# A change to a kernel

A Trainium2 kernel in raw Bass. Each change is traced through the code before it is run; then its result is given, and at the end why.

## The inputs

From the reference program:

~~~python
kernel_name = 'mk_decoder_postln_d1_seqx_r8_61fc00'
~~~

The reference program's inputs, by name, type and shape:

~~~text
x: float32 [4, 256, 256]
ctx_1024: float32 [4, 256, 128]
L0_attn_weight_qkv: float32 [3072, 256]
L0_attn_weight_proj: float32 [256, 2048]
L0_xattn_in_proj_w: float32 [256, 128]
L0_xattn_conv_w: float32 [256, 1, 4]
L0_xattn_conv_b: float32 [256]
L0_xattn_x_proj_w: float32 [40, 256]
L0_xattn_dt_proj_w: float32 [256, 8]
L0_xattn_dt_proj_b: float32 [256]
L0_xattn_A_log: float32 [256, 16]
L0_xattn_D: float32 [256]
L0_ffn_W_up: float32 [256, 256]
L0_ffn_W_down: float32 [256, 256]
L0_ffn_W_gate: float32 [8, 256]
L0_ffn_W_expert: float32 [256, 256]
~~~

## The kernel

This version passes the check below. Parts that the changes do not touch are left out, as marked.

~~~python
from contextlib import ExitStack
import concourse.bass as bass
from concourse import mybir
ALU = mybir.AluOpType
ACT = mybir.ActivationFunctionType
AX = mybir.AxisListType
F32 = mybir.dt.float32
F16 = mybir.dt.float16
BF16 = mybir.dt.bfloat16
I32 = mybir.dt.int32
P = 128
B, S, HID = 4, 256, 256
NH, NKV, D = 16, 4, 128
QPG = NH // NKV
GW = (QPG + 2) * D
NG = B * NKV
T = B * S
KT = HID // P
DM, NS, DC, DTR = 128, 16, 4, 8
DT = 256 // P
NE = 8
# ... lines 22 to 27 stand in the diff
Y_OUT = 1.0 / 256.0
MASKED = -3.0e38
SMALL = 0.01
def batch_group(i):
    return (i // NKV, i % NKV) if isinstance(i, int) else ((i >> 2) & 3, i & 3)
def decoder_kernel(nc, xT, x, wqkvT, wpT, ctxT, inT, conv_w, conv_b, xprojT, dtT, dt_b, A_log, D_skip,
                   upT, downT, gateT, expert, out):
    bc_rows = nc.dram_tensor("bc_rows", (2 * NS, T), F32, kind="Internal").ap()
    with ExitStack() as ctx:
        def sb(name, shape, dt=F32):
            return ctx.enter_context(nc.sbuf_tensor(name, shape, dt))
        def sem(name):
            return ctx.enter_context(nc.semaphore(name))
        xT_f = sb("xT_f", [P, KT, T])
        xT_hi = sb("xT_hi", [P, KT, T], F16)
# ... lines 43 to 49 left out
        resid = sb("resid", [P, B * KT, HID])
# ... lines 51 to 62 left out
        ident = sb("ident", [P, P])
# ... lines 64 to 68 left out
        cb = sb("cb", [P, DT])
        xp_w = sb("xp_w", [P, DT, DTR + 2 * NS])
        dt_w = sb("dt_w", [DTR, 2 * P])
        dtb = sb("dtb", [P, DT])
        a_mat = sb("a_mat", [P, DT, NS])
        d_col = sb("d_col", [P, DT])
        u = sb("u", [P, DT, T])
        dt = sb("dt", [P, DT, T])
        du = sb("du", [P, DT, T])
        y_acc = sb("y_acc", [P, DT, T])
        decay = sb("decay", [P, DT, T])
        drive = sb("drive", [P, DT, T])
        h_st = sb("h_st", [P, DT, B * (S + DC - 1)])
        b_row = sb("b_row", [P, T])
        c_row = sb("c_row", [P, 2, T])
# ... lines 84 to 96 stand in the diff
        top_s = sb("top_s", [P, 2 * B, 1])
        top_r = sb("top_r", [P, 2 * B, 1])
        rw = sb("rw", [P, 2 * B, 2])
        rw_sum = sb("rw_sum", [P, 2 * B, 1])
        ctx_sb = du[:, 0, :]
        x_pad = h_st[:].rearrange("p j (b l) -> p j b l", b=B)
        wq_flat = wqkv_f[:].rearrange("p k n -> p (k n)")
        z_silu = wq_flat[:, 0:2048].rearrange("p (t n) -> p t n", n=HID)
        gated = wq_flat[:, 2048:4096].rearrange("p (t n) -> p t n", n=HID)
        x2T = wq_flat[:, 4096:6144].rearrange("p (k t) -> p k t", k=KT)
        wp_flat = wp_f[:].rearrange("p h n -> p (h n)")
# ... lines 108 to 114 stand in the diff
        ps_pt = [bank[5], bank[6]]
        x_loaded, x_rest_loaded = sem("x_loaded"), sem("x_rest_loaded")
        wq0_loaded, wq1_loaded, wq_loaded = sem("wq0_loaded"), sem("wq1_loaded"), sem("wq_loaded")
        wp0_loaded, wp_loaded = sem("wp0_loaded"), sem("wp_loaded")
        ctx_loaded, cw_loaded, scanw_loaded, late_loaded = sem("ctx_loaded"), sem("cw_loaded"), sem("scanw_loaded"), sem("late_loaded")
        bc_stored, b_loaded, c_loaded, out_stored = sem("bc_stored"), sem("b_loaded"), sem("c_loaded"), sem("out_stored")
        pad_zeroed, consts, consts_b = sem("pad_zeroed"), sem("consts"), sem("consts_b")
        x_hi_done, x_lo_done, x_rest_lo = sem("x_hi_done"), sem("x_lo_done"), sem("x_rest_lo")
        wq_hi_done, wq_lo_done = sem("wq_hi_done"), sem("wq_lo_done")
        wp_hi_done, wp_lo_done = sem("wp_hi_done"), sem("wp_lo_done")
        in_done, pad_done, conv0_done, conv1_done, u_done = (sem("in_done"), sem("pad_done"), sem("conv0_done"),
                                                             sem("conv1_done"), sem("u_done"))
        xp_done, xdbl_done, dtp_done, dt_out = sem("xp_done"), sem("xdbl_done"), sem("dtp_done"), sem("dt_out")
        sp_exp, sp_ln, series0, a_exp, a_done = sem("sp_exp"), sem("sp_ln"), sem("series0"), sem("a_exp"), sem("a_done")
        series1, dt_log, dt_ready, du_done = sem("series1"), sem("dt_log"), sem("dt_ready"), sem("du_done")
        qk_ready, v_ready, qk_hi, qkv_out = sem("qk_ready"), sem("v_ready"), sem("qk_hi"), sem("qkv_out")
        scores_ready, max_done, exp_done = sem("scores_ready"), sem("max_done"), sem("exp_done")
        rsum_ready, probs_ready = sem("rsum_ready"), sem("probs_ready")
# ... lines 133 to 147 stand in the diff
        def loop(engine, start, end):
            return nc.Fori(start, end, engines=[engine], hint_back_edge=True)
        @block.sync
        def _(sp):
            xT_v = xT.rearrange("(k p) t -> p k t", p=P)
            wq_v = wqkvT.rearrange("(k p) n -> p k n", p=P)
            wp_v = wpT.rearrange("(h p) n -> p h n", p=P)
            sp.dma_start(ctx_sb, ctxT).then_inc(ctx_loaded, 16)
            sp.dma_start(in_w[:], inT).then_inc(ctx_loaded, 16)
            sp.dma_start(xT_f[:, :, 0:S], xT_v[:, :, 0:S]).then_inc(x_loaded, 16)
            sp.dma_start(wqkv_f[:, :, 0:GW], wq_v[:, :, 0:GW]).then_inc(wq0_loaded, 16)
            sp.dma_start(cw[:], conv_w.rearrange("(j p) k -> p j k", p=P)).then_inc(cw_loaded, 16)
            sp.dma_start(wqkv_f[:, :, GW:2 * GW], wq_v[:, :, GW:2 * GW]).then_inc(wq1_loaded, 16)
            sp.dma_start(wp_f[:, 0:QPG, :], wp_v[:, 0:QPG, :]).then_inc(wp0_loaded, 16)
            with nc.allow_non_contiguous_dma(reason="three short columns"):
                sp.dma_start(cb[:], conv_b.rearrange("(j p) -> p j", p=P)).then_inc(scanw_loaded, 16)
                sp.dma_start(dtb[:], dt_b.rearrange("(j p) -> p j", p=P)).then_inc(scanw_loaded, 16)
                sp.dma_start(d_col[:], D_skip.rearrange("(j p) -> p j", p=P)).then_inc(scanw_loaded, 16)
            sp.dma_start(xp_w[:], xprojT.rearrange("(j p) n -> p j n", p=P)).then_inc(scanw_loaded, 16)
            sp.dma_start(dt_w[:], dtT).then_inc(scanw_loaded, 16)
            sp.dma_start(a_mat[:], A_log.rearrange("(j p) n -> p j n", p=P)).then_inc(scanw_loaded, 16)
            sp.dma_start(wqkv_f[:, :, 2 * GW:], wq_v[:, :, 2 * GW:]).then_inc(wq_loaded, 16)
            sp.dma_start(wp_f[:, QPG:, :], wp_v[:, QPG:, :]).then_inc(wp_loaded, 16)
            sp.dma_start(xT_f[:, :, S:], xT_v[:, :, S:]).then_inc(x_rest_loaded, 16)
# ... lines 172 to 179 stand in the diff
            sp.dma_start(b_row[:], bc_rows[0:1, :].broadcast_to((P, T))).then_inc(b_loaded, 16)
            sp.dma_start(c_row[:, 0, :], bc_rows[NS:NS + 1, :].broadcast_to((P, T))).then_inc(c_loaded, 16)
            sp.wait_ge(c_loaded, 16)
            sp.dma_start(c_row[:, 1, :], bc_rows[NS + 1:NS + 2, :].broadcast_to((P, T))).then_inc(c_loaded, 16)
            with sp.Fori(1, NS - 2, 2) as n:
                for m in range(2):
                    sp.wait_ge(drive_ready, 2 * n + 2 * m)
                    sp.dma_start(b_row[:], bc_rows[bass.ds(n + m, 1), :].broadcast_to((P, T))).then_inc(b_loaded, 16)
                    sp.wait_ge(c_loaded, 16 * n + 16 * (m + 1))
                    sp.wait_ge(hc_ready, 2 * n + 2 * m)
                    sp.dma_start(c_row[:, m, :], bc_rows[bass.ds(n + (NS + 1 + m), 1), :].broadcast_to((P, T))
                                 ).then_inc(c_loaded, 16)
            sp.wait_ge(drive_ready, 2 * NS - 2)
# ... lines 193 to 199 stand in the diff
        def _(pe):
            def products(o, lhs, rhs, start=True, stop=True, skip=False):
                n = len(lhs)
                for k in range(n):
                    (lh, ll), (rh, rl) = lhs[k], rhs[k]
# ... lines 205 to 208 left out
            def wq(g, off):
                return [(wqkv_hi[:, k, bass.ds(g * GW + off, D)], wqkv_lo[:, k, bass.ds(g * GW + off, D)]) for k in range(KT)]
            def xt(at, n):
                return [(xT_hi[:, k, bass.ds(at, n)], xT_lo[:, k, bass.ds(at, n)]) for k in range(KT)]
# ... lines 213 to 217 left out
            def k_unit(i):
                b, g = batch_group(i)
                products(ps_qkv(i, 2)[:, 0:S], wq(g, QPG * D), xt(b * S, S)).then_inc(qk_ready, 1)
# ... lines 221 to 296 left out
            def step(i, last=False, at=lambda place: None):
                transposes(i, 0)
                pe.wait_ge(qkv_out, 4 * i + 4)
                transposes(i, 1)
                at("q01")
                if not last:
                    q_unit(i + 1, 0)
                pv(i, 0)
                pv(i, 1)
                at("pv1")
                transposes(i, 2)
                transposes(i, 3)
                if not last:
                    pe.wait_ge(qkv_out, 4 * i + 5)
                    at("q23")
                    q_unit(i + 1, 1)
                at("pr01")
                project(i, 0)
                at("k")
                if not last:
                    pe.wait_ge(qkv_out, 4 * i + 6)
                    k_unit(i + 1)
                pv(i, 2)
                pv(i, 3)
                at("pv3")
                if not last:
                    pe.wait_ge(qkv_out, 4 * i + 7)
                    pe.wait_ge(exp_done, 4 * i + 4)
                    scores(i + 1)
                    at("v")
                    v_unit(i + 1)
                at("pr23")
                project(i, 1)
                at("end")
            def in_step0(place):
                if place == "q01":
                    pe.wait_ge(wq_lo_done, 2)
                elif place == "pr01":
                    pe.wait_ge(wp_lo_done, 1)
                elif place == "v":
                    pe.wait_ge(pt_out, QPG)
# ... lines 338 to 341 left out
                elif place == "end":
                    pe.wait_ge(xdbl_done, 2)
            def in_step1(place):
                if place == "q01":
                    pe.wait_ge(wq_lo_done, 3)
                elif place == "pr01":
                    pe.wait_ge(wp_lo_done, 2)
                elif place == "k":
# ... lines 350 to 410 stand in the diff
                act.wait_ge(in_done, 2 * j + c + 1)
                act.activation(x_pad[:, j, 2 * c:2 * c + 2, DC - 1:],
                               bank[4 + 2 * j + c][:].rearrange("p (b l) -> p b l", b=2), ACT.Copy).then_inc(pad_done, 1)
            def wq_high(g):
                w = slice(g * GW, (g + 1) * GW)
                act.activation(wqkv_hi[:, :, w], wqkv_f[:, :, w], ACT.Copy, scale=W_SCALE).then_inc(wq_hi_done, 1)
            act.wait_ge(x_loaded, 16)
            act.activation(xT_hi[:, :, 0:S], xT_f[:, :, 0:S], ACT.Copy).then_inc(x_hi_done, 1)
# ... lines 419 to 426 left out
            def qk_high(i, unit):
                act.wait_ge(qk_ready, 3 * i + unit + 1)
                o, n = ((q_hi[:, 0:512], 512), (q_hi[:, 512:1024], 512), (k_hi[:], 256))[unit]
                act.activation(o, ps_qkv(i, unit)[:, 0:n], ACT.Copy, scale=QK_OUT).then_inc(qk_hi, 1)
# ... lines 431 to 450 left out
            def scan_decay(n, j):
                act.wait_ge(scan_done, 2 * n + j + 1)
                act.activation(decay[:, j, :].rearrange("p (b l) -> p b l", b=B)[:, :, 1:],
                               dt[:, j, :].rearrange("p (b l) -> p b l", b=B)[:, :, 1:], ACT.Exp,
                               scale=a_mat[:, j, bass.ds(n, 1)]).then_inc(decay_ready, 1)
# ... lines 456 to 461 left out
            def step(i, slot, last=False):
                pt_copy(i, 0)
                pt_copy(i, 1)
                if not last:
                    qk_high(i + 1, 0)
                o_high(i, 0)
                pt_copy(i, 2)
                pt_copy(i, 3)
                if not last:
                    slot("q23")
                    qk_high(i + 1, 1)
                slot("k")
                if not last:
                    qk_high(i + 1, 2)
                slot("o")
                o_high(i, 1)
                if not last:
                    for h in range(QPG):
                        exps(i + 1, h)
                slot("end")
            def in_step0(slot):
# ... lines 483 to 487 left out
                if slot == "o":
                    act.wait_ge(conv0_done, DC)
                    act.activation(u[:, 0, :], decay[:, 0, :], ACT.Silu, bias=cb[:, 0:1]).then_inc(u_done, 1)
                    act.wait_ge(conv1_done, 2 * DC - 1)
                    act.activation(u[:, 1, :], decay[:, 1, :], ACT.Silu, bias=cb[:, 1:2]).then_inc(u_done, 1)
                if slot == "end":
                    for c in range(2):
                        act.wait_ge(xp_done, c + 1)
                        act.activation(xdbl[:, c * 512:(c + 1) * 512], bank[5 + c][0:DTR + 2 * NS, :],
                                       ACT.Copy).then_inc(xdbl_done, 1)
            def dt_copy(j, c):
                act.wait_ge(dtp_done, 2 * j + c + 1)
                w = slice(c * 512, (c + 1) * 512)
                act.activation(decay[:, j, w], bank[5 + c][:], ACT.Abs, bias=dtb[:, j:j + 1])
                act.activation(du[:, j, w], bank[5 + c][:], ACT.Relu, bias=dtb[:, j:j + 1]).then_inc(dt_out, 1)
            def soft_exp(j):
                act.wait_ge(dt_out, 2 * j + 2)
                act.activation(decay[:, j, :], decay[:, j, :], ACT.Exp, scale=-1.0).then_inc(sp_exp, 1)
            def soft_log(j):
                act.wait_ge(sp_exp, j + 1)
                act.activation(dt[:, j, :], decay[:, j, :], ACT.Ln, bias=1.0).then_inc(sp_ln, 1)
            def in_step1(slot):
                if slot == "k":
# ... lines 511 to 521 stand in the diff
                    soft_log(1)
                    act.preload_act_table(ACT.Exp)
            def in_step3(slot):
                if slot == "k":
                    act.wait_ge(a_done, 1)
# ... lines 527 to 529 left out
                scan_slots(0)(slot)
            def scan_slots(n):
                return lambda slot: scan_decay(n, "ko".index(slot)) if slot in "ko" else None
            step(0, in_step0)
            step(1, in_step1)
            step(2, in_step2)
            step(LAG, in_step3)
# ... lines 537 to 559 stand in the diff
            dve.tensor_tensor(xT_lo[:, :, 0:S], xT_f[:, :, 0:S], xT_hi[:, :, 0:S], ALU.subtract).then_inc(x_lo_done, 1)
            def wq_low(g):
                dve.wait_ge(wq_hi_done, g + 1)
                w = slice(g * GW, (g + 1) * GW)
                dve.scalar_tensor_tensor(out=wqkv_lo[:, :, w], in0=wqkv_f[:, :, w], scalar=W_SCALE, in1=wqkv_hi[:, :, w],
                                         op0=ALU.mult, op1=ALU.subtract).then_inc(wq_lo_done, 1)
            def wp_low(g):
                dve.wait_ge(wp_hi_done, g + 1)
                w = slice(g * QPG, (g + 1) * QPG)
                dve.scalar_tensor_tensor(out=wp_lo[:, w, :], in0=wp_f[:, w, :], scalar=W_SCALE, in1=wp_hi[:, w, :],
                                         op0=ALU.mult, op1=ALU.subtract).then_inc(wp_lo_done, 1)
            def conv_tap(k):
                acc = decay[:, 0, :].rearrange("p (b l) -> p b l", b=B)
                if k == 0:
# ... lines 574 to 576 left out
                    dve.tensor_scalar(acc, x_pad[:, 0, :, 0:S], cw[:, 0, 0:1], None, ALU.mult).then_inc(conv0_done, 1)
                else:
                    dve.wait_ge(conv0_done, k)
                    dve.scalar_tensor_tensor(out=acc, in0=x_pad[:, 0, :, k:k + S], scalar=cw[:, 0, k:k + 1], in1=acc,
                                             op0=ALU.mult, op1=ALU.add).then_inc(conv0_done, 1)
# ... lines 582 to 596 left out
            def normalise_probs(i, h):
                dve.wait_ge(exp_done, 4 * i + h + 1)
# ... lines 599 to 601 left out
                dve.tensor_scalar(e_sb[:, h, P:], e_sb[:, h, P:], rsum[:, h, 1:2], None, ALU.mult).then_inc(probs_ready, 1)
            def add_projection(i):
                dve.wait_ge(proj_done, 2 * i + 2)
                if not (isinstance(i, int) and i == 0):
                    dve.wait_ge(proj_added, i)
                r = resid[:, bass.ds(batch_group(i)[0] * 2, 2), :].rearrange("p a n -> p (a n)")
                dve.scalar_tensor_tensor(out=r, in0=ps_proj[:], scalar=Y_OUT, in1=r, op0=ALU.mult,
                                         op1=ALU.add).then_inc(proj_added, 1)
            def o_low(i, pair):
                dve.wait_ge(o_hi_done, 2 * i + pair + 1)
                dve.tensor_tensor(o_lo[:, 2 * pair:2 * pair + 2, :].rearrange("p h s -> p (h s)"), ps_o[:],
                                  o_hi[:, 2 * pair:2 * pair + 2, :].rearrange("p h s -> p (h s)"),
                                  ALU.subtract).then_inc(o_lo_done, 1)
            def scan(n, j):
# ... lines 616 to 622 stand in the diff
                dve.wait_ge(scan_done, 2 * n + j + 3)
                dve.wait_ge(c_loaded, 16 * n + 16)
                dve.tensor_tensor(h_st[:, j, 0:T], h_st[:, j, 0:T], c_row[:, bass.ds(n & 1, 1), :].rearrange("p a t -> p (a t)"),
                                  ALU.mult).then_inc(hc_ready, 1)
# ... lines 627 to 637 left out
            def step(i, slot, last=False):
                normalise_probs(i, 2)
                normalise_probs(i, 3)
                slot(0)
                if not last:
                    qkv_low(i + 1, 0)
                if not (isinstance(i, int) and i == 0):
                    add_projection(i - 1)
                o_low(i, 0)
                slot(1)
                if not last:
                    qkv_low(i + 1, 1)
                slot(2)
                if not last:
                    qkv_low(i + 1, 2)
                slot(3)
                o_low(i, 1)
                if not last:
                    row_max(i + 1)
                    normalise_probs(i + 1, 0)
                    v_copy(i + 1)
                    normalise_probs(i + 1, 1)
# ... lines 660 to 698 left out
            def in_step2(slot):
                if slot == 0:
                    series_of_tile0()
                if slot == 3:
                    softplus(0)
            def in_step3(slot):
                if slot == 1:
                    softplus(1)
                scan_slots(0)(slot)
            def scan_slots(n):
                def slot(s):
                    if s >= 2 or not (isinstance(n, int) and n == 0):
                        (scan, times_c)[s % 2](*((n - 1, 1) if s < 2 else (n, 0)))
                return slot
            step(0, in_step0)
            step(1, in_step1)
            step(2, in_step2)
# ... lines 716 to 764 stand in the diff
                dve.wait_ge(route_exp, b + 1)
                dve.tensor_tensor(top_s[:, two, :], top_e[:, two, 0:1], top_e[:, two, 1:2], ALU.add).then_inc(route, 1)
                dve.wait_ge(route, n + 4)
                dve.reciprocal(top_r[:, two, :], top_s[:, two, :]).then_inc(route, 1)
                dve.wait_ge(route, n + 5)
                dve.tensor_tensor(rw[:, two, :], top_e[:, two, :], top_r[:, two, :].broadcast_to((P, 2, 2)),
# ... lines 771 to 788 stand in the diff
            pool.memset(mask_f[:], 0.0).then_inc(consts, 1)
            pool.memset(mhalf[:], -0.5)
            pool.memset(ident[:], 0.0).then_inc(consts, 1)
            pool.wait_ge(consts, 2)
            pool.affine_select(out=ident[:], in_=ident[:], compare_op=ALU.not_equal, fill=1.0, base=0, pattern=[[-1, P]],
                               channel_multiplier=1).then_inc(consts, 1)
            pool.affine_select(out=mask_f[:], in_=mask_f[:], compare_op=ALU.is_ge, fill=MASKED, base=0, pattern=[[-1, P]],
                               channel_multiplier=1).then_inc(consts, 1)
            pool.wait_ge(consts, 4)
            pool.tensor_copy(ident_b[:], ident[:]).then_inc(consts_b, 1)
            pool.tensor_copy(mask_b[:], mask_f[:]).then_inc(consts_b, 1)
            def wq_high(g):
                w = slice(g * GW, (g + 1) * GW)
                pool.tensor_scalar(wqkv_hi[:, :, w], wqkv_f[:, :, w], W_SCALE, 1.0, ALU.mult, ALU.mult).then_inc(wq_hi_done, 1)
            def wp_high(g):
                w = slice(g * QPG, (g + 1) * QPG)
                pool.tensor_scalar(wp_hi[:, w, :], wp_f[:, w, :], W_SCALE, 1.0, ALU.mult, ALU.mult).then_inc(wp_hi_done, 1)
            def conv_tap(k):
# ... lines 807 to 812 left out
                pool.tensor_scalar(acc if k == 0 else tap, x_pad[:, 1, :, k:k + S], cw[:, 1, k:k + 1], 1.0, ALU.mult,
                                   ALU.mult).then_inc(conv1_done, 1)
# ... lines 815 to 833 left out
            for j in range(DT):
                pool.wait_ge(u_done, j + 1)
                pool.tensor_scalar(y_acc[:, j, :], u[:, j, :], d_col[:, j:j + 1], 1.0, ALU.mult, ALU.mult).then_inc(acc_done, 1)
            def dt_u(j):
                pool.wait_ge(dt_ready, j + 1)
                pool.tensor_tensor(du[:, j, :], dt[:, j, :], u[:, j, :], ALU.mult).then_inc(du_done, 1)
            def drive_in(n, j):
                pool.wait_ge(b_loaded, 16 * n + 16)
                pool.wait_ge(scan_done, 2 * n + j + 1)
                pool.tensor_tensor(drive[:, j, :], du[:, j, :], b_row[:], ALU.mult).then_inc(drive_ready, 1)
            def accumulate(n, j):
                pool.wait_ge(hc_ready, 2 * n + j + 1)
                pool.wait_ge(acc_done, 2 * n + j + 1)
                pool.tensor_tensor(y_acc[:, j, :], y_acc[:, j, :], h_st[:, j, 0:T], ALU.add).then_inc(acc_done, 1)
            e, r = decay[:, 1, :], drive[:, 1, :]
            pool.wait_ge(sp_exp, 2)
            pool.tensor_scalar(r, e, 1.0 / 3.0, -0.5, ALU.mult, ALU.add).then_inc(series1, 1)
            pool.wait_ge(series1, 1)
            pool.tensor_tensor(r, r, e, ALU.mult).then_inc(series1, 1)
            pool.wait_ge(series1, 2)
            pool.tensor_scalar(r, r, 1.0, 1.0, ALU.mult, ALU.add).then_inc(series1, 1)
            pool.wait_ge(series1, 3)
            pool.tensor_tensor(r, r, e, ALU.mult).then_inc(series1, 1)
            for j in range(DT):
# ... lines 858 to 877 stand in the diff
    import numpy as np
    import concourse.bacc as bacc
    from concourse.bass_utils import run_bass_kernel_spmd
    x2 = np.asarray(x).reshape(B * S, HID)
    layout = {
        "xT": x2.T, "x": x2, "wqkvT": np.asarray(L0_attn_weight_qkv).T, "wpT": np.asarray(L0_attn_weight_proj).T,
        "ctxT": np.asarray(ctx_1024).reshape(B * S, DM).T, "inT": np.asarray(L0_xattn_in_proj_w).T,
# ... lines 885 to 887 left out
        "gateT": np.asarray(L0_ffn_W_gate).T, "expert": L0_ffn_W_expert,
# ... lines 889 to 899 left out
~~~

## The check

Each version is built for the chip and then run in the instruction-level simulator with its race detector on. The run must end, and the outputs must be finite and agree with the reference within bounds. A version can fail by a data race, a semaphore race, a deadlock, NaN or inf, wrong values, a read of memory that it has not written, or a refusal by the build. The simulator fills memory that was never written with NaN and refuses most reads of bytes that still belong to an earlier tile.

## Change 1, to the kernel above

~~~diff
--- before.py
+++ after.py
@@ -22,6 +22,8 @@
 EPS = 1e-5
 PE, ACTE, DVE, POOL = (mybir.EngineType.PE, mybir.EngineType.Activation, mybir.EngineType.DVE, mybir.EngineType.Pool)
 LAG = 3
+PE_TILE = DT * (NG - 1 - LAG) - 1
+TILES = DT * NS
 W_SCALE = 64.0
 QK_OUT = float(D) ** -0.25 / W_SCALE
 V_OUT = 1.0 / 16.0
@@ -84,13 +86,13 @@
         xdbl = sb("xdbl", [DTR + 2 * NS, T])
         up_w = sb("up_w", [P, KT, HID])
         down_w = sb("down_w", [P, KT, HID])
-        gate_w = sb("gate_w", [P, KT, NE])
-        exp_w = sb("exp_w", [P, KT, HID])
+        exp_w = sb("exp_w", [P, KT, HID + NE])
         stats = sb("stats", [P, 2 * B, 6])
         mv = sb("mv", [P, 2 * B, 2])
+        rstd = sb("rstd", [P, 2 * B])
         veps = sb("veps", [P, 2 * B])
-        rstd = sb("rstd", [P, 2 * B])
         mhalf = sb("mhalf", [P, 2 * B])
+        shift = sb("shift", [P, 2 * B])
         top = sb("top", [P, 2 * B, 8])
         top_d = sb("top_d", [P, 2 * B, 2])
         top_e = sb("top_e", [P, 2 * B, 2])
@@ -108,7 +110,9 @@
         hidden = wp_flat[:, 0:2048].rearrange("p (k t) -> p k t", k=KT)
         res3 = wp_flat[:, 2048:4096].rearrange("p (t n) -> p t n", n=HID)
         res2 = y_acc[:].rearrange("p j (t n) -> p (j t) n", n=HID)
-        bank = [ctx.enter_context(nc.psum_tensor(f"bank{n}", [P, 512], F32)) for n in range(8)]
+        y_ps = ctx.enter_context(nc.psum_tensor("y_ps", [P, 4, 512], F32))
+        bank = [y_ps[:, n, :] for n in range(4)]
+        bank += [ctx.enter_context(nc.psum_tensor(f"bank{n}", [P, 512], F32))[:] for n in range(4, 8)]
         ps_s0 = bank[0][:].rearrange("p (h t) -> p h t", h=QPG)
         ps_s1 = [bank[1 + n][:].rearrange("p (h t) -> p h t", h=2) for n in range(2)]
         ps_proj, ps_o = bank[4], bank[7]
@@ -133,15 +137,16 @@
         pt_ready, pt_out = sem("pt_ready"), sem("pt_out")
         pv_done, o_hi_done, o_lo_done = sem("pv_done"), sem("o_hi_done"), sem("o_lo_done")
         proj_done, proj_added = sem("proj_done"), sem("proj_added")
-        decay_ready, drive_ready, scan_done, hc_ready, acc_done = (sem("decay_ready"), sem("drive_ready"), sem("scan_done"),
-                                                                   sem("hc_ready"), sem("acc_done"))
-        st_done, mv_done, veps_done, rstd_done = sem("st_done"), sem("mv_done"), sem("veps_done"), sem("rstd_done")
+        decay_ready, drive_ready, scan_done, hc_ready, acc_done, ysum_done = (
+            sem("decay_ready"), sem("drive_ready"), sem("scan_done"), sem("hc_ready"), sem("acc_done"), sem("ysum_done"))
+        st_done, mv_done, veps_done = sem("st_done"), sem("mv_done"), sem("veps_done")
+        rstd_done, shift_done = sem("rstd_done"), sem("shift_done")
         x1_ready, z_ready, gated_ready, gT_ready, res2_ready = (sem("x1_ready"), sem("z_ready"), sem("gated_ready"),
                                                                 sem("gT_ready"), sem("res2_ready"))
         x2_ready, x2T_ps, x2T_ready = sem("x2_ready"), sem("x2T_ps"), sem("x2T_ready")
-        up_done, relu_done, gates_done, moe_done = sem("up_done"), sem("relu_done"), sem("gates_done"), sem("moe_done")
-        route, route_exp, mix_done, res3_ready, y_ready = (sem("route"), sem("route_exp"), sem("mix_done"),
-                                                           sem("res3_ready"), sem("y_ready"))
+        up_done, relu_done, expert_done, down_done = sem("up_done"), sem("relu_done"), sem("expert_done"), sem("down_done")
+        route, route_exp, mix_done = sem("route"), sem("route_exp"), sem("mix_done")
+        y_ready, y_last_ready = sem("y_ready"), sem("y_last_ready")
         def ps_qkv(i, unit):
             return bank[3 + unit if isinstance(i, int) and i == 0 else 3]
         block = ctx.enter_context(nc.Block())
@@ -172,8 +177,8 @@
             sp.dma_start(resid[:], x.rearrange("(t p) n -> p t n", p=P)).then_inc(late_loaded, 16)
             sp.dma_start(up_w[:], upT.rearrange("(k p) n -> p k n", p=P)).then_inc(late_loaded, 16)
             sp.dma_start(down_w[:], downT.rearrange("(k p) n -> p k n", p=P)).then_inc(late_loaded, 16)
-            sp.dma_start(gate_w[:], gateT.rearrange("(k p) n -> p k n", p=P)).then_inc(late_loaded, 16)
-            sp.dma_start(exp_w[:], expert.rearrange("(k p) n -> p k n", p=P)).then_inc(late_loaded, 16)
+            sp.dma_start(exp_w[:, :, HID:], gateT.rearrange("(k p) n -> p k n", p=P)).then_inc(late_loaded, 16)
+            sp.dma_start(exp_w[:, :, 0:HID], expert.rearrange("(k p) n -> p k n", p=P)).then_inc(late_loaded, 16)
             sp.wait_ge(xdbl_done, 2)
             sp.dma_start(bc_rows, xdbl[DTR:, :]).then_inc(bc_stored, 16)
             sp.wait_ge(bc_stored, 16)
@@ -193,7 +198,7 @@
             sp.dma_start(b_row[:], bc_rows[NS - 1:NS, :].broadcast_to((P, T))).then_inc(b_loaded, 16)
             out_v = out.rearrange("b (a p) n -> b p a n", p=P)
             for b in range(B):
-                sp.wait_ge(y_ready, 2 * b + 2)
+                sp.wait_ge(y_ready if b < B - 1 else y_last_ready, 2 * b + 2 if b < B - 1 else 2)
                 sp.dma_start(out_v[b], res3[:, 2 * b:2 * b + 2, :]).then_inc(out_stored, 16)
             sp.wait_ge(out_stored, 16 * B)
         @block.tensor
@@ -350,61 +355,95 @@
                     pe.wait_ge(pt_out, 2 * QPG)
                     dt_proj(0, 0)
                     dt_proj(0, 1)
-                elif place == "v":
-                    pe.wait_ge(dt_out, 1)
+                elif place == "end":
+                    pe.wait_ge(dt_out, 2)
+                    pe.wait_ge(wq_lo_done, NKV)
+                    pe.wait_ge(wp_lo_done, NKV)
+                    pe.wait_ge(x_rest_lo, 2)
+            def in_step2(place):
+                if place == "k":
+                    pe.wait_ge(pt_out, 3 * QPG)
                     dt_proj(1, 0)
-                    pe.wait_ge(dt_out, 2)
                     dt_proj(1, 1)
                 elif place == "end":
                     pe.wait_ge(dt_out, 4)
-                    pe.wait_ge(wq_lo_done, NKV)
-                    pe.wait_ge(wp_lo_done, NKV)
-                    pe.wait_ge(x_rest_lo, 2)
+            def in_last_step(place):
+                if place == "k":
+                    add_tile(PE_TILE)
+                elif place == "pr23":
+                    add_tile(PE_TILE + 1)
             step(0, at=in_step0)
             step(1, at=in_step1)
-            with loop(PE, 2, NG - 1) as i:
+            step(2, at=in_step2)
+            with loop(PE, 3, NG - 1) as i:
                 step(i)
-            step(NG - 1, last=True)
+            def add_tile(m):
+                j = m % DT
+                if m < PE_TILE + DT:
+                    pe.wait_ge(exp_done, 4 * NG)
+                    pe.wait_ge(qkv_out, 4 * NG)
+                pe.wait_ge(hc_ready, m + 1)
+                for c in range(2):
+                    a = pe.matmul(y_ps[:, 2 * j + c, :], ident[:], h_st[:, j, c * 512:(c + 1) * 512],
+                                  start=m < PE_TILE + DT, stop=m >= TILES - DT)
+                a.then_inc(ysum_done, 1)
+            step(NG - 1, last=True, at=in_last_step)
+            pe.wait_ge(acc_done, DT + PE_TILE)
+            for j in range(DT):
+                for c in range(2):
+                    pe.matmul(y_ps[:, 2 * j + c, :], ident[:], y_acc[:, j, c * 512:(c + 1) * 512], start=False, stop=False)
+            for m in range(PE_TILE + 2, TILES):
+                add_tile(m)
             pe.wait_ge(late_loaded, 16 * 5)
+            pe.wait_ge(proj_added, NG)
             for b in range(B):
                 pe.wait_ge(gated_ready, b + 1)
                 for a in range(2):
                     for j in range(2):
-                        m = pe.transpose(bank[b][:, a * HID + j * P:a * HID + (j + 1) * P],
+                        m = pe.transpose(bank[4 + b][:, a * HID + j * P:a * HID + (j + 1) * P],
                                          gated[:, 2 * b + j, a * P:(a + 1) * P], ident[:])
                 m.then_inc(gT_ready, 1)
-            pe.wait_ge(proj_added, NG)
-            for b in range(B):
+            def x2_transposes(b):
                 pe.wait_ge(x2_ready, 2 * b + 2)
                 for k in range(KT):
                     for a in range(2):
-                        m = pe.transpose(bank[4 + b][:, k * S + a * P:k * S + (a + 1) * P],
+                        m = pe.transpose(bank[b][:, k * S + a * P:k * S + (a + 1) * P],
                                          res2[:, 2 * b + a, k * P:(k + 1) * P], ident[:])
                 m.then_inc(x2T_ps, 1)
-            for b in range(B):
+            def up(b):
                 pe.wait_ge(x2T_ready, b + 1)
                 for o in range(2):
                     for k in range(KT):
-                        m = pe.matmul(bank[b][:, o * S:(o + 1) * S], up_w[:, k, o * P:(o + 1) * P],
+                        m = pe.matmul(bank[4 + b][:, o * S:(o + 1) * S], up_w[:, k, o * P:(o + 1) * P],
                                       x2T[:, k, b * S:(b + 1) * S], start=k == 0, stop=k == KT - 1)
                 m.then_inc(up_done, 1)
-                for t in range(2 * b, 2 * b + 2):
+            def expert_and_down(b):
+                for t in (2 * b, 2 * b + 1):
+                    if t < 4:
+                        pe.wait_ge(x2T_ready, t + 1)
+                    else:
+                        pe.wait_ge(mix_done, 4 * ((t - 4) // 2) + t % 2 + 1)
                     for k in range(KT):
-                        m = pe.matmul(bank[4][:, t * NE:(t + 1) * NE], x2T[:, k, t * P:(t + 1) * P], gate_w[:, k, :],
+                        m = pe.matmul(bank[t % 4][:, 0:HID + NE], x2T[:, k, t * P:(t + 1) * P], exp_w[:, k, :],
                                       start=k == 0, stop=k == KT - 1)
-                m.then_inc(gates_done, 1)
-            for t in range(2 * B):
-                o = bank[(5, 6, 7, 0, 1, 2)[t % 6]]
-                pe.wait_ge(relu_done, t // 2 + 1 if t < 6 else B)
-                if t == 3:
-                    pe.wait_ge(relu_done, 3)
-                if t >= 6:
-                    pe.wait_ge(mix_done, 2 * (t - 5))
-                for k in range(KT):
-                    pe.matmul(o[:, 0:HID], hidden[:, k, t * P:(t + 1) * P], down_w[:, k, :], start=k == 0, stop=k == KT - 1)
-                for k in range(KT):
-                    m = pe.matmul(o[:, HID:], x2T[:, k, t * P:(t + 1) * P], exp_w[:, k, :], start=k == 0, stop=k == KT - 1)
-                m.then_inc(moe_done, 1)
+                    m.then_inc(expert_done, 1)
+                pe.wait_ge(relu_done, b + 1)
+                for t in (2 * b, 2 * b + 1):
+                    for k in range(KT):
+                        m = pe.matmul(bank[4 + b][:, (t % 2) * HID:(t % 2 + 1) * HID], hidden[:, k, t * P:(t + 1) * P],
+                                      down_w[:, k, :], start=k == 0, stop=k == KT - 1)
+                m.then_inc(down_done, 1)
+            x2_transposes(0)
+            x2_transposes(1)
+            up(0)
+            x2_transposes(2)
+            up(1)
+            x2_transposes(3)
+            up(2)
+            expert_and_down(0)
+            up(3)
+            for b in range(1, B):
+                expert_and_down(b)
         @block.scalar
         def _(act):
             def pad(j, c):
@@ -511,11 +550,10 @@
                     dt_copy(0, 0)
                     dt_copy(0, 1)
                     soft_exp(0)
-                if slot == "end":
+            def in_step2(slot):
+                if slot == "k":
                     dt_copy(1, 0)
                     dt_copy(1, 1)
-            def in_step2(slot):
-                if slot == "q23":
                     soft_exp(1)
                 if slot == "o":
                     soft_log(0)
@@ -537,23 +575,52 @@
             with loop(ACTE, LAG + 1, NG - 1) as i:
                 step(i, scan_slots(i - LAG))
             step(NG - 1, scan_slots(NG - 1 - LAG), last=True)
-            for n in range(NS - LAG, NS):
+            def x1(b):
+                act.wait_ge(shift_done, b + 1)
+                for t in (2 * b, 2 * b + 1):
+                    act.activation(resid[:, t, :], resid[:, t, :], ACT.Identity, bias=shift[:, t:t + 1],
+                                   scale=rstd[:, t:t + 1]).then_inc(x1_ready, 1)
+            for n in range(NG - LAG, NS):
                 for j in range(DT):
                     scan_decay(n, j)
+                if n == NG - LAG:
+                    x1(0)
+                    x1(1)
+                elif n == NS - 2:
+                    x1(2)
+                    x1(3)
             for b in range(B):
                 act.wait_ge(x1_ready, 2 * b + 2)
                 act.activation(z_silu[:, 2 * b:2 * b + 2, :], resid[:, 2 * b:2 * b + 2, :], ACT.Silu).then_inc(z_ready, 1)
-            for b in range(B):
+            act.preload_act_table(ACT.Exp)
+            def x2T_copy(b):
                 act.wait_ge(x2T_ps, b + 1)
-                act.activation(x2T[:, :, b * S:(b + 1) * S], bank[4 + b][:].rearrange("p (k s) -> p k s", k=KT),
+                act.activation(x2T[:, :, b * S:(b + 1) * S], bank[b].rearrange("p (k s) -> p k s", k=KT),
                                ACT.Copy).then_inc(x2T_ready, 1)
-            for b in range(B):
+            def relu(b):
                 act.wait_ge(up_done, b + 1)
-                act.activation(hidden[:, :, b * S:(b + 1) * S], bank[b][:].rearrange("p (k s) -> p k s", k=KT),
+                act.activation(hidden[:, :, b * S:(b + 1) * S], bank[4 + b].rearrange("p (k s) -> p k s", k=KT),
                                ACT.Relu).then_inc(relu_done, 1)
-            for b in range(B):
+            def route_exps(b):
                 act.wait_ge(route, 7 * b + 3)
                 act.activation(top_e[:, 2 * b:2 * b + 2, :], top_d[:, 2 * b:2 * b + 2, :], ACT.Exp).then_inc(route_exp, 1)
+            def last_norm(b):
+                act.wait_ge(shift_done, B + b + 1)
+                for t in (2 * b, 2 * b + 1):
+                    act.activation(res3[:, t, :], res3[:, t, :], ACT.Identity, bias=shift[:, t:t + 1],
+                                   scale=rstd[:, t:t + 1]).then_inc(y_ready, 1)
+            x2T_copy(0)
+            x2T_copy(1)
+            relu(0)
+            x2T_copy(2)
+            relu(1)
+            x2T_copy(3)
+            relu(2)
+            route_exps(0)
+            relu(3)
+            for b in range(1, B):
+                route_exps(b)
+                last_norm(b - 1)
         @block.vector
         def _(dve):
             dve.wait_ge(x_hi_done, 1)
@@ -616,7 +683,10 @@
                 m = 2 * n + j
                 dve.wait_ge(decay_ready, m + 1)
                 dve.wait_ge(drive_ready, m + 1)
-                dve.wait_ge(acc_done, m + 1)
+                if isinstance(m, int) and m >= PE_TILE + DT:
+                    dve.wait_ge(ysum_done, m - DT - PE_TILE + 1)
+                else:
+                    dve.wait_ge(acc_done, m + 1)
                 dve.tensor_tensor_scan(h_st[:, j, 0:T], decay[:, j, :], drive[:, j, :], 0.0, ALU.mult,
                                        ALU.add).then_inc(scan_done, 1)
             def times_c(n, j):
@@ -716,49 +786,65 @@
             step(LAG, in_step3)
             with loop(DVE, LAG + 1, NG - 1) as i:
                 step(i, scan_slots(i - LAG))
-            step(NG - 1, scan_slots(NG - 1 - LAG), last=True)
-            add_projection(NG - 1)
-            dve.wait_ge(proj_added, NG)
-            for n in range(NS - LAG, NS):
-                for s in range(4):
-                    scan_slots(n)(s)
-            scan(NS - 1, 1)
-            times_c(NS - 1, 1)
-            def moments(buf, nth, ready=None, per=1):
-                for t in range(2 * B):
-                    if ready is not None:
-                        dve.wait_ge(ready, (t // per) + 1)
+            def batch_moments(buf, nth, b):
+                n, two = B * nth + b, slice(2 * b, 2 * b + 2)
+                for t in (2 * b, 2 * b + 1):
                     dve.bn_stats(stats[:, t, :], buf[:, t, :]).then_inc(st_done, 1)
-                    if t % 2:
-                        dve.wait_ge(st_done, 8 * nth + t + 1)
-                        for s in (t - 1, t):
-                            dve.bn_aggr(mv[:, s, :], stats[:, s, :]).then_inc(mv_done, 1)
-            def normalise(buf, nth, done):
-                for t in range(2 * B):
-                    dve.wait_ge(rstd_done, 4 * nth + t // 2 + 1)
+                dve.wait_ge(st_done, 2 * n + 2)
+                for t in (2 * b, 2 * b + 1):
+                    dve.bn_aggr(mv[:, t, :], stats[:, t, :]).then_inc(mv_done, 1)
+                dve.wait_ge(mv_done, 2 * n + 2)
+                dve.tensor_scalar(veps[:, two], mv[:, two, 1], EPS, None, ALU.add).then_inc(veps_done, 1)
+            def mean_shift(nth, b):
+                two = slice(2 * b, 2 * b + 2)
+                dve.wait_ge(rstd_done, B * nth + b + 1)
+                dve.scalar_tensor_tensor(out=shift[:, two], in0=mv[:, two, 0], scalar=-1.0, in1=rstd[:, two],
+                                         op0=ALU.mult, op1=ALU.mult).then_inc(shift_done, 1)
+            def normalise(buf, nth, b, done):
+                dve.wait_ge(rstd_done, B * nth + b + 1)
+                for t in (2 * b, 2 * b + 1):
                     dve.tensor_scalar(buf[:, t, :], buf[:, t, :], mv[:, t, 0:1], rstd[:, t:t + 1], ALU.subtract,
                                       ALU.mult).then_inc(done, 1)
-            moments(resid, 0)
-            normalise(resid, 0, x1_ready)
-            dve.wait_ge(acc_done, 2 * NS + 2)
+            def in_last_step(slot):
+                scan_slots(NG - 1 - LAG)(slot)
+                if slot == 2:
+                    batch_moments(resid, 0, 0)
+                    batch_moments(resid, 0, 1)
+            step(NG - 1, in_last_step, last=True)
+            batch_moments(resid, 0, 2)
+            for m in range(PE_TILE + 2, TILES):
+                n, j = divmod(m, DT)
+                scan(n, j)
+                times_c(n, j)
+                if m == PE_TILE + 2:
+                    for b in range(B - 1):
+                        mean_shift(0, b)
+                elif m == PE_TILE + 3:
+                    add_projection(NG - 1)
+                    dve.wait_ge(proj_added, NG)
+                    batch_moments(resid, 0, B - 1)
+                elif m == PE_TILE + 4:
+                    mean_shift(0, B - 1)
+            dve.wait_ge(ysum_done, TILES - PE_TILE)
+            gate_in = y_ps[:].rearrange("p (j c) (b l) -> p (c b) j l", j=DT, b=2)
             for b in range(B):
                 dve.wait_ge(z_ready, b + 1)
-                dve.tensor_tensor(gated[:, 2 * b:2 * b + 2, :], y_acc[:, :, b * S:(b + 1) * S], z_silu[:, 2 * b:2 * b + 2, :],
+                dve.tensor_tensor(gated[:, 2 * b:2 * b + 2, :], gate_in[:, b, :, :], z_silu[:, 2 * b:2 * b + 2, :],
                                   ALU.mult).then_inc(gated_ready, 1)
-            dve.wait_ge(gated_ready, B)
             dve.wait_ge(x1_ready, 2 * B)
             for b in range(B):
+                two = slice(2 * b, 2 * b + 2)
                 dve.wait_ge(gT_ready, b + 1)
-                dve.tensor_tensor(res2[:, 2 * b:2 * b + 2, :], bank[b][:].rearrange("p (a n) -> p a n", a=2),
-                                  resid[:, 2 * b:2 * b + 2, :], ALU.add).then_inc(res2_ready, 1)
-            moments(res2, 1, res2_ready, 2)
-            normalise(res2, 1, x2_ready)
+                dve.tensor_tensor(res2[:, two, :], bank[4 + b].rearrange("p (a n) -> p a n", a=2),
+                                  resid[:, two, :], ALU.add).then_inc(res2_ready, 1)
+                dve.wait_ge(res2_ready, b + 1)
+                batch_moments(res2, 1, b)
+                normalise(res2, 1, b, x2_ready)
             for b in range(B):
-                n = 7 * b
-                two = slice(2 * b, 2 * b + 2)
-                dve.wait_ge(gates_done, B)
+                n, two = 7 * b, slice(2 * b, 2 * b + 2)
                 for t in (2 * b, 2 * b + 1):
-                    dve.max(top[:, t, :], bank[4][:, t * NE:(t + 1) * NE]).then_inc(route, 1)
+                    dve.wait_ge(expert_done, t + 1)
+                    dve.max(top[:, t, :], bank[t % 4][:, HID:HID + NE]).then_inc(route, 1)
                 dve.wait_ge(route, n + 2)
                 dve.tensor_tensor(top_d[:, two, :], top[:, two, 0:2], top[:, two, 0:1].broadcast_to((P, 2, 2)),
                                   ALU.subtract).then_inc(route, 1)
@@ -771,18 +857,22 @@
                                   ALU.mult).then_inc(route, 1)
                 dve.wait_ge(route, n + 6)
                 dve.tensor_tensor(rw_sum[:, two, :], rw[:, two, 0:1], rw[:, two, 1:2], ALU.add).then_inc(route, 1)
-            dve.wait_ge(x2_ready, 2 * B)
-            for t in range(2 * B):
-                o = bank[(5, 6, 7, 0, 1, 2)[t % 6]]
-                dve.wait_ge(moe_done, t + 1)
-                dve.wait_ge(route, 7 * (t // 2) + 7)
-                dve.scalar_tensor_tensor(out=res3[:, t, :], in0=o[:, HID:], scalar=rw_sum[:, t, :], in1=res2[:, t, :],
-                                         op0=ALU.mult, op1=ALU.add).then_inc(mix_done, 1)
-                dve.wait_ge(mix_done, 2 * t + 1)
-                dve.tensor_tensor(res3[:, t, :], o[:, 0:HID], res3[:, t, :], ALU.add).then_inc(mix_done, 1)
-            dve.wait_ge(mix_done, 4 * B)
-            moments(res3, 2)
-            normalise(res3, 2, y_ready)
+                dve.wait_ge(route, n + 7)
+                dve.wait_ge(x2_ready, 2 * b + 2)
+                for t in (2 * b, 2 * b + 1):
+                    dve.scalar_tensor_tensor(out=res3[:, t, :], in0=bank[t % 4][:, 0:HID], scalar=rw_sum[:, t, :],
+                                             in1=res2[:, t, :], op0=ALU.mult, op1=ALU.add).then_inc(mix_done, 1)
+                dve.wait_ge(down_done, b + 1)
+                dve.wait_ge(mix_done, 4 * b + 2)
+                for t in (2 * b, 2 * b + 1):
+                    dve.tensor_tensor(res3[:, t, :], bank[4 + b][:, (t % 2) * HID:(t % 2 + 1) * HID], res3[:, t, :],
+                                      ALU.add).then_inc(mix_done, 1)
+                dve.wait_ge(mix_done, 4 * b + 4)
+                batch_moments(res3, 2, b)
+                if b < B - 1:
+                    mean_shift(2, b)
+                else:
+                    normalise(res3, 2, b, y_last_ready)
         @block.gpsimd
         def _(pool):
             pool.memset(x_pad[:, :, :, 0:DC - 1], 0.0).then_inc(pad_zeroed, 1)
@@ -858,20 +948,26 @@
                 dt_u(j)
                 pool.wait_ge(du_done, j + 1)
                 drive_in(0, j)
-            with loop(POOL, 0, NS - 1) as n:
+            def inverse_std(nth, b):
+                n, two = B * nth + b, slice(2 * b, 2 * b + 2)
+                pool.wait_ge(veps_done, n + 1)
+                pool.tensor_tensor(rstd[:, two], veps[:, two], mhalf[:, two], ALU.pow).then_inc(rstd_done, 1)
+            last = PE_TILE // DT
+            with loop(POOL, 0, last) as n:
                 for j in range(DT):
                     accumulate(n, j)
                     drive_in(n + 1, j)
-            for j in range(DT):
-                accumulate(NS - 1, j)
-            for nth in range(3):
-                for b in range(B):
-                    n = 4 * nth + b
-                    two = slice(2 * b, 2 * b + 2)
-                    pool.wait_ge(mv_done, 2 * n + 2)
-                    pool.tensor_scalar(veps[:, two], mv[:, two, 1], EPS, None, ALU.add).then_inc(veps_done, 1)
-                    pool.wait_ge(veps_done, n + 1)
-                    pool.tensor_tensor(rstd[:, two], veps[:, two], mhalf[:, two], ALU.pow).then_inc(rstd_done, 1)
+            accumulate(last, 0)
+            for n in range(last, NS - 1):
+                for j in range(DT):
+                    if DT * (n + 1) + j == PE_TILE + 4:
+                        for b in range(B - 1):
+                            inverse_std(0, b)
+                    elif DT * (n + 1) + j == PE_TILE + 6:
+                        inverse_std(0, B - 1)
+                    drive_in(n + 1, j)
+            for b in range(B, 3 * B):
+                inverse_std(*divmod(b, B))
 def kernel(x, ctx_1024, L0_attn_weight_qkv, L0_attn_weight_proj, L0_xattn_in_proj_w, L0_xattn_conv_w, L0_xattn_conv_b,
            L0_xattn_x_proj_w, L0_xattn_dt_proj_w, L0_xattn_dt_proj_b, L0_xattn_A_log, L0_xattn_D, L0_ffn_W_up, L0_ffn_W_down,
            L0_ffn_W_gate, L0_ffn_W_expert):
~~~

### Trace

1. Hunks in order.
- Constants: PE_TILE = 2*(16-1-3)-1 = 23, TILES = 32.
- SBUF: gate_w merges into exp_w [P,2,264]; shift [P,8] is new.
- PSUM: y_ps [P,4,512] replaces banks 0-3; `bank` now holds APs.
- Semaphores: ysum_done, shift_done, expert_done, down_done and y_last_ready are new; gates_done, moe_done and res3_ready go.
- SP: two DMAs into exp_w; the batch 3 store waits y_last_ready.
- PE: dt_proj(1,*) moves to step 2, add_tile sums tiles 23..31 in y_ps, and the tail is rebanked.
- ACT: dt_copy(1,*) moves; x1, last_norm and an interleaved tail are added.
- DVE: scan's wait, per-batch moments, the gate input from PSUM, and the mix loop.
- Pool: accumulation stops at tile 22; inverse_std is interleaved.

2. Is each scan tile summed exactly once? Pool's loop runs n = 0..10, giving tiles 0..21, then `accumulate(last, 0)` with last = 11 gives tile 22. acc_done ends at 2+23 = 25. PE takes 23 at "k", 24 at "pr23", then range(25, 32). y_acc enters after `pe.wait_ge(acc_done, DT + PE_TILE)` = 25. The partition of tiles is exact, and ysum_done ends at 9 = TILES - PE_TILE.

3. Can a scan overwrite h_st under a reader? Scan 23 waits acc_done 24 (tile 21 added) and scan 24 waits 25 (tile 22). Scan 25 is an int and waits ysum_done 1, tile 23. Scan 28 waits 4, tile 26; scan 31 waits 7, tile 29. Each is the previous user of the same j. PE reads only after hc_ready m+1. The loop-held m never reaches 25: the last step has n = 12, whose slots run tiles 23 and 24.

4. Accumulation bits: tile 23 (j=1) starts banks 2 and 3, and tile 24 (j=0) starts banks 0 and 1, each with a full 512-column first matmul. y_acc and the later tiles use start=False; tiles 30 and 31 stop. The Trainium skill's PSUM page says a first_mm clears only its own bank's bits, so project in bank 4 and the P·V products in bank 7 do no harm. ident.T @ h equals h, all operands fp32 in SBUF. The output is one bank per matmul.

5. Are banks 0-3 free when tile 23 arrives? `pe.wait_ge(exp_done, 4 * NG)` = 64 covers all exps of group 15, and row_max precedes them. `qkv_out` 64 covers the v copy and the last bank-3 readers. The last step issues no q, k, v or scores.

6. Does the last step deadlock? PE at "k" needs hc_ready 24, from DVE slot(1), after o_low(15,0). That needs o_high(15,0), fed by pv 0 and 1, which PE issued before "k". PE at "pr23" needs hc_ready 25, from slot(3), ahead of o_low(15,1). Scan 24 needs ACT's "k" decay and Pool's drive 24, neither waiting on PE's tile 24. Progress holds.

7. Pool's placement of inverse_std: `== PE_TILE + 4` puts batches 0-2 before drive 27. They need veps_done 3, set before DVE's tile 25. DVE's mean_shift after tile 25 needs rstd_done 3; Pool first does drives 25 and 26. Drive 26 needs scan 24 and b_row 13, which SP loads after drive_ready 26 and, in its preceding trip, hc_ready 24. All are available. Batch 3 sits before drive 29 and needs veps_done 4, set after tile 26. DVE after tile 27 waits rstd_done 4; Pool's drive 28 needs scan 26 and b_row 14, the latter behind hc_ready 26 and drive_ready 28. No cycle.

8. ACT there: decays 26 and 27 need scans 24 and 25, then x1(0) and x1(1) need shift_done 2, after DVE tile 25. Decays 28 and 29 need scans 26 and 27, then x1(3) needs shift_done 4, after tile 27. DVE's tile 28 already has its decay. This closes too.

9. Are moments taken on finished resid? Batches 0 and 1 contain groups 0..7. Batch 2 needs group 11; add_projection(14) waited proj_added 14, so groups 0..13 had landed. Batch 3 has `dve.wait_ge(proj_added, NG)`. Same-engine reads are thus fenced by semaphores, as the VectorE page demands.

10. Moved dt_proj(1,*): banks 5 and 6 hold group 2's transposes; pt_out 12 covers their four copies. Tile 0's outputs were consumed by dt_out 2 at step 1's end. `pe.wait_ge(dt_out, 4)` at step 2's end protects them from group 3's transposes. ACT reaches its "k" slot after pt_copy 2 and 3 and qk_high(3,1), all fed before PE's "k". soft_exp(1) precedes soft_log(1) and Pool's sp_exp 2. The bodies of dt_proj, softplus and series_of_tile0 are left out.

11. Gate input: `"p (j c) (b l) -> p (c b) j l"` has strides c 512 and b 256, so (c b) merges at stride 256, batch = 2c+b, and j steps 1024. The shape is [P,2,256], matching z_silu. Only one input is PSUM. ysum_done 9 orders the read. Whether the builder merges c and b is not shown, but the strides permit it.

12. Tail banks. gT goes to bank 4+b, with bank 4 released by proj_added 16. Transposes of x2 go to bank b; PE has waited all four gated_ready. up(b) reuses 4+b after x2T_ready b+1, downstream of the res2 add. Expert t<4 waits x2T_ready t+1, exactly bank t's copy. t=4 waits mix_done 1, t=5 2, t=6 5, t=7 6: each is the first mix of t-4, issued behind its max. down(b) waits relu_done b+1 before overwriting bank 4+b.

13. Tail order: PE's expert_and_down(0) needs relu 1 and x2T 2; ACT's route_exps(0) comes after relu(2), whose up(2) is issued before. relu(3) needs up(3), behind down(0), which needs only relu 1. DVE batch 0 needs route_exp 1 and down_done 1. No loop of waits appears. Seven route increments per batch match the n+7 wait.

14. Norm buffers: x1 reads shift and rstd after shift_done; their rewrites follow `dve.wait_ge(x1_ready, 2 * B)`. nth 2 moments follow x2_ready. veps_done reaches 12, and Pool's divmod over 4..11 matches the order. last_norm(0..2) waits shift_done 5, 6, 7 and yields y_ready 6. Batch 3 gives y_last_ready 2, and SP asks exactly 2. x*rstd - mean*rstd is the same value.

15. Loads: exp_w columns 256..263 take the gate, 0..255 the expert weights; late_loaded still totals 80. SBUF growth is tens of bytes.

16. Nothing printed fails. The riskiest new access is PE's accumulation over score banks and its reads of h_st, closed by exp_done 64 and `dve.wait_ge(ysum_done, m - DT - PE_TILE + 1)`. The residual doubt is the unseen helper bodies and the rearrange merge. The forecast is a pass.

Verdict before the run: it passes the check (chance of passing: 84 in 100).

### Result

The version passed the check.

## Why change 1 passed

A near version produced NaN or inf:

~~~text
NonfiniteError: dt.float32@wp_f_set+3328:[[4096, 128], [1, 256]]_scaled_and_biased has 107 nonfinite elements, 0.3265380859375%
~~~

From that version to this one (the hunks that bear on the fault; 5 others are left out):

~~~diff
--- before.py
+++ after.py
@@ -91,4 +91,6 @@
         mv = sb("mv", [P, 2 * B, 2])
         rstd = sb("rstd", [P, 2 * B])
+        veps = sb("veps", [P, 2 * B])
+        mhalf = sb("mhalf", [P, 2 * B])
         shift = sb("shift", [P, 2 * B])
         top = sb("top", [P, 2 * B, 8])
@@ -792,10 +795,12 @@
                     dve.bn_aggr(mv[:, t, :], stats[:, t, :]).then_inc(mv_done, 1)
                 dve.wait_ge(mv_done, 2 * n + 2)
-                dve.tensor_scalar(rstd[:, two], mv[:, two, 1], EPS, -0.5, ALU.add, ALU.mult).then_inc(rstd_done, 1)
-                dve.wait_ge(rstd_done, n + 1)
-                if with_shift:
-                    dve.scalar_tensor_tensor(out=shift[:, two], in0=mv[:, two, 0], scalar=-1.0, in1=rstd[:, two],
-                                             op0=ALU.mult, op1=ALU.mult).then_inc(shift_done, 1)
-            def normalise(buf, b, done):
+                dve.tensor_scalar(veps[:, two], mv[:, two, 1], EPS, None, ALU.add).then_inc(veps_done, 1)
+            def mean_shift(nth, b):
+                two = slice(2 * b, 2 * b + 2)
+                dve.wait_ge(rstd_done, B * nth + b + 1)
+                dve.scalar_tensor_tensor(out=shift[:, two], in0=mv[:, two, 0], scalar=-1.0, in1=rstd[:, two],
+                                         op0=ALU.mult, op1=ALU.mult).then_inc(shift_done, 1)
+            def normalise(buf, nth, b, done):
+                dve.wait_ge(rstd_done, B * nth + b + 1)
                 for t in (2 * b, 2 * b + 1):
                     dve.tensor_scalar(buf[:, t, :], buf[:, t, :], mv[:, t, 0:1], rstd[:, t:t + 1], ALU.subtract,
@@ -859,11 +869,14 @@
                                       ALU.add).then_inc(mix_done, 1)
                 dve.wait_ge(mix_done, 4 * b + 4)
-                batch_moments(res3, 2, b, b < B - 1)
-                if b == B - 1:
-                    normalise(res3, b, y_ready)
+                batch_moments(res3, 2, b)
+                if b < B - 1:
+                    mean_shift(2, b)
+                else:
+                    normalise(res3, 2, b, y_last_ready)
         @block.gpsimd
         def _(pool):
             pool.memset(x_pad[:, :, :, 0:DC - 1], 0.0).then_inc(pad_zeroed, 1)
             pool.memset(mask_f[:], 0.0).then_inc(consts, 1)
+            pool.memset(mhalf[:], -0.5)
             pool.memset(ident[:], 0.0).then_inc(consts, 1)
             pool.wait_ge(consts, 2)
@@ -936,4 +949,8 @@
                 pool.wait_ge(du_done, j + 1)
                 drive_in(0, j)
+            def inverse_std(nth, b):
+                n, two = B * nth + b, slice(2 * b, 2 * b + 2)
+                pool.wait_ge(veps_done, n + 1)
+                pool.tensor_tensor(rstd[:, two], veps[:, two], mhalf[:, two], ALU.pow).then_inc(rstd_done, 1)
             last = PE_TILE // DT
             with loop(POOL, 0, last) as n:
@@ -944,5 +961,12 @@
             for n in range(last, NS - 1):
                 for j in range(DT):
+                    if DT * (n + 1) + j == PE_TILE + 4:
+                        for b in range(B - 1):
+                            inverse_std(0, b)
+                    elif DT * (n + 1) + j == PE_TILE + 6:
+                        inverse_std(0, B - 1)
                     drive_in(n + 1, j)
+            for b in range(B, 3 * B):
+                inverse_std(*divmod(b, B))
 def kernel(x, ctx_1024, L0_attn_weight_qkv, L0_attn_weight_proj, L0_xattn_in_proj_w, L0_xattn_conv_w, L0_xattn_conv_b,
            L0_xattn_x_proj_w, L0_xattn_dt_proj_w, L0_xattn_dt_proj_b, L0_xattn_A_log, L0_xattn_D, L0_ffn_W_up, L0_ffn_W_down,
~~~

The easiest thing to lose is the value of `rstd`. It must be (variance + EPS) to the power -0.5, for all three norms.

Here DVE writes `veps` with `ALU.add`. Pool waits `veps_done` and runs `pool.tensor_tensor(rstd[:, two], veps[:, two], mhalf[:, two], ALU.pow)`, where `mhalf` holds -0.5. DVE's readers of `rstd` wait `rstd_done`. ACT's readers wait `shift_done`, which DVE raises only after its own wait on `rstd_done`.

The near version has `dve.tensor_scalar(rstd[:, two], mv[:, two, 1], EPS, -0.5, ALU.add, ALU.mult)`. That is -0.5 times (variance + EPS), so each norm multiplies by a term that grows with variance. Output scale goes roughly with the cube of input scale, and three norms compound it.

The message names `wp_f_set+3328`. `res3` starts at 2048 and a tile is 256 wide, so this is tile 5, batch 2, in ACT's scale-and-bias form. 107 of 32768 elements are nonfinite, which is 0.3265 percent. Tiles 0 to 4 had evidently passed that form. A few elements overflowing fp32 is the likely mechanism; the message does not print magnitudes.

The deciding rule, power instead of product, comes from the code.

On a chip. No chip run of this version is shown, and a pass in the simulator leaves that open.

The trace in hindsight. The forecast was right. The counts recompute: 9 PE tiles (23 to 31), `acc_done` 25, `mix_done` waits 1, 2, 5, 6, `veps_done` 12. Steps 2, 3, 7 and 12 carried the pass for order. Step 14 came nearest to the near version's fault: it proved x*rstd - mean*rstd equal to the old form, but never checked that `rstd` itself is an inverse root through `ALU.pow`. Step 10 rested on the left-out bodies of `dt_proj`, `softplus` and `series_of_tile0`; step 11 left the builder's merge of c and b open. The pass settles both doubts for the simulator.

To carry over. When a norm's inverse deviation is moved between engines or fused into one instruction, evaluate the scalar formula op by op (add, then power -0.5) as well as its waits. A finite but growing scale can first appear as nonfinite values several norms later.
